# A change to a kernel

A Trainium2 kernel in Tile. Each change is traced through the code before it is run; then its result is given, and at the end why.

## The inputs

The reference program's inputs, by name, type and shape:

~~~text
x: float32 [3125, 256]
src: int32 [50000]
dst: int32 [50000]
edge_attr_64: float32 [50000, 64]
edge_type_16: int32 [50000]
edge_weight: float32 [50000]
edge_weight1: float32 [50000, 1]
node_type_100: int32 [3125]
node_vec1: float32 [3125, 1]
L0_gnn_weight: float32 [16, 256, 256]
L0_ffn_router_w: float32 [8, 256]
L0_ffn_w1: float32 [8, 256, 256]
L0_ffn_b1: float32 [8, 256]
L0_ffn_w2: float32 [8, 256, 256]
L0_ffn_b2: float32 [8, 256]
L1_gnn_embed_table: float32 [100, 256]
L1_gnn_W_dist: float32 [64, 256]
L1_gnn_b_dist: float32 [256]
L1_gnn_W_comb: float32 [512, 256]
L1_gnn_b_comb: float32 [256]
L1_ffn_attention_mask: float32 [8, 1, 1, 128]
L1_ffn_wr: float32 [256, 1]
L1_ffn_br: float32 [1]
L1_ffn_w1: float32 [256, 1024]
L1_ffn_b1: float32 [1024]
L1_ffn_w2: float32 [1024, 256]
L1_ffn_b2: float32 [256]
L2_gnn_W_self: float32 [256, 256]
L2_gnn_W_func: float32 [256, 256]
L2_gnn_W_att: float32 [1, 576]
L2_ffn_gate_w: float32 [256, 16]
L2_ffn_gate_b: float32 [16]
L2_ffn_w1: float32 [16, 256, 512]
L2_ffn_b1: float32 [16, 512]
L2_ffn_w2: float32 [16, 512, 256]
L2_ffn_b2: float32 [16, 256]
L2_ffn_gamma: float32 [256]
L2_ffn_beta: float32 [256]
L3_gnn_W_proj: float32 [256, 256]
L3_gnn_b_proj: float32 [256]
L3_gnn_W_l: float32 [256, 256]
L3_gnn_b_l: float32 [256]
L3_gnn_W_r: float32 [256, 256]
L3_gnn_gamma: float32 [256]
L3_gnn_beta: float32 [256]
L3_ffn_gamma: float32 [256]
L3_ffn_beta: float32 [256]
L3_ffn_Wr: float32 [256, 8]
L3_ffn_br: float32 [8]
L3_ffn_W1: float32 [8, 256, 512]
L3_ffn_b1: float32 [8, 512]
L3_ffn_W2: float32 [8, 512, 256]
L3_ffn_b2: float32 [8, 256]
~~~

## The kernel

This version passes the check below. Parts that the changes do not touch are left out, as marked.

~~~python
import math
from contextlib import ExitStack, contextmanager
import concourse.bass as bass
import concourse.tile as tile
from concourse import mybir
from concourse._compat import with_exitstack
from concourse.masks import make_identity
F32 = mybir.dt.float32
BF16 = mybir.dt.bfloat16
I32 = mybir.dt.int32
AF = mybir.ActivationFunctionType
OP = mybir.AluOpType
AX = mybir.AxisListType
PSUM = bass.MemoryType.PSUM
DRAM = bass.MemoryType.DRAM
EN = mybir.EngineType
P = 128
N = 3125
NT = 25
NP = NT * P
NV = N - (NT - 1) * P
D = 256
# ... lines 23 to 29 stand in the diff
LN_EPS = 1e-5
GB = 4
GR_BUFS = 9
ROWS = 24
W_BUFS = 2
GT = 5
# ... lines 36 to 39 left out
KB = -(-KEEP // P)
TN = P
TV = NV
NX = NP
NW = 392
NE = NW * P
NG = NW // 8
# ... lines 47 to 52 stand in the diff
    n = min(E, (t + n) * P * E / N)
    most = n + 6 * math.sqrt(n * (1 - n / E))
    return min(NG, math.ceil((most / P + 1) / 8) + 1)
DONE = [groups_before(t, n) for t, n in FLOWS]
LAST = [8 * g - 9 if g < NG else NW - 2 for g in DONE]
SEGS = [g - 1 if g < NG else NG for g in DONE]
# ... lines 59 to 61 left out
V_X, V_N, V_Q, V_M = 0, D, 2 * D, 2 * D + 2
# ... lines 63 to 69 left out
def places(n, chunk):
    return n * chunk[2] * chunk[3]
Q_SRC, Q_DST, Q_EW = range(3)
RW = 4
PERIOD = 2 * P * E // (N * P)
BG_EVERY, BG_FIRST, BG_THEN, BG_LAST, ZEROS = 2, 27, range(100, 116), 300, 150
@with_exitstack
def tile_gnn_ffn(ctx: ExitStack, tc: tile.TileContext, a: dict, out: bass.AP):
    nc = tc.nc
    per = ctx.enter_context(tc.tile_pool(name="per", bufs=1))
    small = ctx.enter_context(tc.tile_pool(name="small", bufs=2))
    dram = ctx.enter_context(tc.tile_pool(name="dram", bufs=1, space=DRAM))
    ctx.enter_context(nc.allow_non_contiguous_dma(reason="layouts of small operands"))
    banks = {}
    @contextmanager
    def psums(**bufs):
        with tc.tile_pool(name="psum", bufs=1, space=PSUM) as p:
            before = dict(banks)
            banks["pool"], banks["bufs"] = p, bufs
            yield
            banks.update(before)
    def ps(tag, shape):
        return banks["pool"].tile(shape, F32, name=tag, tag=tag, bufs=banks["bufs"][tag])
    flip = [0]
    def evac(dst, src):
        flip[0] ^= 1
        if flip[0]:
            nc.scalar.copy(dst, src)
        else:
            nc.vector.tensor_copy(dst, src)
    def bcast(src, n, pool, name):
        t = pool.tile([P, n], F32, name=name)
        nc.sync.dma_start(t, bass.AP(tensor=src.tensor, offset=src.offset, ap=[[0, P], [1, n]]))
        return t
    def words(t):
        return t.rearrange("q e -> (q e)").rearrange("(i o) -> i o", o=1)
    def gather(dst, table, idx):
        return nc.gpsimd.indirect_dma_start(
            out=dst, out_offset=None, in_=table, in_offset=bass.IndirectOffsetOnAxis(ap=idx, axis=0))
    def put(table, idx, src):
        return nc.gpsimd.indirect_dma_start(
            out=table, out_offset=bass.IndirectOffsetOnAxis(ap=idx, axis=0), in_=src, in_offset=None)
    def scatter(table, idx, src, group):
        st = put(table, idx, src)
        tc.declare_no_dep(st.ins, group=group, reason="each row has one place")
        tc.add_to_no_dep_group(group, st.ins)
    ident = per.tile([P, P], F32, name="ident")
    ones = per.tile([P, P], F32, name="ones")
    upper = per.tile([P, P], F32, name="upper")
    iota_f = per.tile([P, P], F32, name="iota_f")
    iota_p = per.tile([P, 1], F32, name="iota_p")
# ... lines 121 to 135 left out
    ews = per.tile([EP, ET], F32, name="ews")
    srcf = per.tile([EP, ET], F32, name="srcf")
    def flat(v):
        return v.rearrange("(p t) -> p t", p=EP)
    nc.gpsimd.memset(ones, 1.0)
    make_identity(nc, ident)
    nc.gpsimd.iota(iota_f, pattern=[[1, P]], base=0, channel_multiplier=0,
                   allow_small_or_imprecise_dtypes=True)
    nc.gpsimd.iota(iota_p, pattern=[[0, 1]], base=0, channel_multiplier=1,
                   allow_small_or_imprecise_dtypes=True)
    nc.gpsimd.affine_select(out=upper, in_=ones, compare_op=OP.is_gt, fill=0.0, base=0,
                            pattern=[[1, P]], channel_multiplier=-1)
# ... lines 148 to 151 left out
    nc.vector.tensor_single_scalar(valid, iota_p, float(NV), op=OP.is_lt)
    def rsq_steps(s, key, v, n, pool, pre="rs_", bufs=2):
        m = v.shape[0]
        ve = pool.tile([P, n], F32, name=f"{pre}v{n}", bufs=bufs)[:m]
        r = pool.tile([P, n], F32, name=f"{pre}r{n}", bufs=bufs)[:m]
        q = pool.tile([P, n], F32, name=f"{pre}q{n}", bufs=bufs)[:m]
        s[key] = r
        nc.vector.tensor_scalar_add(ve, v, LN_EPS)
        yield
        nc.vector.tensor_scalar(q.bitcast(I32), ve.bitcast(I32), 1, None, op0=OP.arith_shift_right)
        yield
        nc.vector.tensor_scalar(r.bitcast(I32), q.bitcast(I32), -1.0, float(0x5F3759DF), op0=OP.mult, op1=OP.add)
        yield
        for _ in range(3):
            nc.vector.scalar_tensor_tensor(q, r, -0.5, r, op0=OP.mult, op1=OP.mult)
            yield
            nc.vector.tensor_tensor(q, q, ve, op=OP.mult)
            yield
            nc.vector.scalar_tensor_tensor(r, q, 1.5, r, op0=OP.add, op1=OP.mult)
            yield
    def rsqrt(v, n, pool=small, bufs=2):
        s = {}
        for _ in rsq_steps(s, "r", v, n, pool, bufs=bufs):
            pass
        return s["r"]
    def ln(dst, src, n, gamma=None, beta=None):
        m = src.shape[0]
        st = small.tile([P, n, 6], F32, name=f"ln_st{n}")[:m]
        mv = small.tile([P, n, 2], F32, name=f"ln_mv{n}")[:m]
# ... lines 181 to 184 left out
        for t in range(n):
            nc.vector.tensor_scalar(dst[:, t, :], src[:, t, :], mv[:, t, 0:1], r[:, t : t + 1],
                                    op0=OP.subtract, op1=OP.mult)
            if gamma is not None:
                nc.vector.tensor_mul(dst[:, t, :], dst[:, t, :], gamma)
                nc.vector.tensor_add(dst[:, t, :], dst[:, t, :], beta)
    def groups(g):
        return [(t, min(g, NT - t)) for t in range(0, NT, g)]
    def transpose(dst, src, n, copy=evac):
        for k in range(2):
            pt = ps("tp", [P, n, P])
            for i in range(n):
                nc.tensor.transpose(pt[:, i, :], src[:, i, k * P : (k + 1) * P], ident)
            copy(dst[:, k, :].rearrange("p (i j) -> p i j", j=P), pt)
# ... lines 199 to 203 left out
    def top2_steps(lg, nt, n, pool, comb, res, pre=""):
        h = lg.shape[0]
        io = iota_f[:h, :n].unsqueeze(1).to_broadcast([h, nt, n])
        m = [pool.tile([P, nt], F32, name=f"{pre}t2_m{i}_{nt}")[:h] for i in range(2)]
        oh = [pool.tile([P, nt, n], F32, name=f"{pre}t2_o{i}_{nt}")[:h] for i in range(2)]
        w = pool.tile([P, nt, n], F32, name=f"{pre}t2_w_{nt}")[:h]
        ix = pool.tile([P, nt], F32, name=f"{pre}t2_ix_{nt}")[:h]
        def full(x):
            return x.unsqueeze(2).to_broadcast([h, nt, n])
        for i in range(2):
            nc.vector.tensor_reduce(m[i], lg, axis=AX.X, op=OP.max)
# ... lines 215 to 219 left out
            nc.vector.tensor_reduce(ix, w, axis=AX.X, op=OP.min)
            yield
            nc.vector.tensor_tensor(oh[i], io, full(ix), op=OP.is_equal)
            yield
            if i == 0:
                nc.vector.scalar_tensor_tensor(lg, oh[0], -BIG, lg, op0=OP.mult, op1=OP.add)
# ... lines 226 to 236 left out
        nc.vector.tensor_tensor(comb, oh[0], full(s), op=OP.mult)
        yield
        nc.vector.tensor_tensor(w, oh[1], full(d), op=OP.mult)
# ... lines 240 to 242 left out
        res["oh"], res["w"] = oh, (s, d)
    def top2(lg, nt, n, pool, comb):
        res = {}
        for _ in top2_steps(lg, nt, n, pool, comb, res):
            pass
        return res["oh"], res["w"]
    rec2 = dram.tile([E + P, 2], F32, name="rec2")
    dsr = dram.tile([EP + 1, ET], F32, name="dsr")
    tabt = dram.tile([NP * 16, 2 * D], F32, name="tabt")
    part0 = dram.tile([RB, D], F32, name="part0")
    part1 = dram.tile([FRONT + RB, D], F32, name="part1")
    tabr = dram.tile([NP, VW], F32, name="tabr")
    tab2 = dram.tile([NP, ZW], F32, name="tab2")
# ... lines 256 to 265 stand in the diff
        nc.vector.scalar_tensor_tensor(lof, hif, -128.0, dstf, op0=OP.mult, op1=OP.add)
        return hif, lof, dstf
    def onehots(eb, hif, lof, b):
        oh = eb.tile([EP, BT, 32], BF16, name="e_oh")
        ol = eb.tile([EP, BT, P], BF16, name="e_ol")
        s = slice(b * BT, (b + 1) * BT)
        nc.vector.tensor_tensor(oh, iota_f[:EP, :32].unsqueeze(1).to_broadcast([EP, BT, 32]),
                                hif[:, s].unsqueeze(2).to_broadcast([EP, BT, 32]), op=OP.is_equal)
        nc.vector.tensor_tensor(ol, iota_f[:EP, :].unsqueeze(1).to_broadcast([EP, BT, P]),
                                lof[:, s].unsqueeze(2).to_broadcast([EP, BT, P]), op=OP.is_equal)
        return oh, ol
    def before_nodes(pool, eb, hif, lof, pre):
        pc = ps("acc", [32, P])
        for b in range(ET // BT):
            oh, ol = onehots(eb, hif, lof, b)
            for i in range(BT):
                j = b * BT + i
                nc.tensor.matmul(pc, oh[:, i, :], ol[:, i, :], start=(j == 0), stop=(j == ET - 1))
        degr = pool.tile([32, P], F32, name=pre + "degr")
        deg = pool.tile([P, 32], F32, name=pre + "deg")
        beg = pool.tile([P, 32], F32, name=pre + "beg")
        tot = pool.tile([P, 32], F32, name=pre + "tot")
        run = pool.tile([P, 32], F32, name=pre + "run")
        nc.vector.tensor_copy(degr, pc)
        pt = ps("tp", [P, 32])
        nc.tensor.transpose(pt, degr, ident[:32, :32])
        nc.vector.tensor_copy(deg, pt)
        pb = ps("tp", [P, 2, 32])
        nc.tensor.matmul(pb[:, 0, :], upper, deg, start=True, stop=True)
        nc.tensor.matmul(pb[:, 1, :], ones, deg, start=True, stop=True)
        nc.vector.tensor_copy(tot, pb[:, 1, :])
        nc.vector.tensor_tensor_scan(run, ones[:, :32], tot, 0.0, op0=OP.mult, op1=OP.add)
        nc.vector.tensor_sub(run, run, tot)
        nc.vector.tensor_tensor(beg, run, pb[:, 0, :], op=OP.add)
        return beg
    w1st = ctx.enter_context(ExitStack())
    wb = w1st.enter_context(tc.tile_pool(name="wb", bufs=1))
# ... lines 303 to 305 left out
    wd = wb.tile([P, D], F32, name="w_d")
    bd = wb.tile([P, D], F32, name="w_bd")
    X0 = wb.tile([P, NT, D], F32, name="n_x")
    nrmW = wb.tile([P, NW], F32, name="e_nrm")
    codeW = wb.tile([P, NW], I32, name="e_code")
    dstW = wb.tile([P, NW], F32, name="e_dst")
# ... lines 312 to 328 stand in the diff
    def load_x(t, n):
        nc.sync.dma_start(X0[:, t : t + n, :], rows_of(a["x"], t, n))
    def load_rel(engine, k, r, n):
        engine.dma_start(wrel[:, k, r : r + n], a["L0_gnn_weight"][r : r + n, k * P : (k + 1) * P, :].rearrange("r p o -> p r o"))
# ... lines 333 to 354 stand in the diff
    def flat_row(i, n):
        return trow[i].rearrange("p t d -> p (t d)")[:, :n]
    def species(t):
# ... lines 358 to 443 stand in the diff
    def flatb():
        return bank().rearrange("p i d -> p (i d)")
    def tp(width):
        return flatb()[:, :width]
    class Search:
        def __init__(self, pool, bufs, m, node, begin, pre):
            self.pool, self.bufs, self.m, self.node, self.begin, self.pre = pool, bufs, m, node, begin, pre
            self.row = pool.tile([P, NT], F32, name=pre + "row")
            self.rowi = pool.tile([P, NT], I32, name=pre + "rowi")
            self.rows = {}
        def heads(self, t):
            junk = self.bufs.tile([P, EP], F32, name="q_heads")
            nc.vector.tensor_scalar(junk, first, self.node[:, t : t + 1], None, op0=OP.is_lt, op1=OP.add,
                                    accum_out=self.row[:, t : t + 1])
        def places(self, s):
            row = self.row[:, s]
            nc.vector.tensor_scalar(row, row, 1.0, None, op0=OP.max)
            nc.vector.tensor_copy(self.rowi[:, s], row)
            nc.vector.tensor_scalar(row, row, float(ET), -float(ET), op0=OP.mult, op1=OP.add)
        def fetch(self, t):
            self.rows[t] = self.bufs.tile([P, ET], F32, name="q_rows", bufs=3)
            gather(self.rows[t][: self.m], dsr, self.rowi[: self.m, t : t + 1])
        def count(self, t):
            r = self.rows.pop(t)
            m = self.m
            nc.vector.tensor_scalar(r[:m], r[:m], self.node[:m, t : t + 1], None, op0=OP.is_lt, op1=OP.add,
                                    accum_out=self.begin[:m, t : t + 1])
# ... lines 471 to 488 stand in the diff
        yield
    xn_of, xt_of = {}, {}
    def normed(t):
        r, b = scale.pop(t)
        xn_of[t] = pp.tile([P, D], F32, name="n_xn", bufs=2)
        nc.scalar.activation(xn_of[t], X0[:, t, :], AF.Identity, bias=b, scale=r)
    def flipped(t):
        xn = xn_of.pop(t)
        pt = bank()
        for k in range(2):
            nc.tensor.transpose(pt[:, 0, k * P : (k + 1) * P], xn[:, k * P : (k + 1) * P], ident)
        xt_of[t] = pp.tile([P, 2, P], F32, name="n_xt", bufs=2)
        nc.scalar.copy(xt_of[t].rearrange("p k c -> p (k c)"), pt[:, 0, :])
    tabv = tabt.rearrange("(n r) d -> n (r d)", r=16)
    stage = {}
    def chunk(c, pool):
        t, i = divmod(c, 8)
        if i % 2 == 0:
            o = stage[0] = pool.tile([P, 4, 2, D], F32, name="n_tst", bufs=4)
            e = trow[t // 5][:, t % 5, :].unsqueeze(1).to_broadcast([P, 4, D])
            if i % 4:
                nc.scalar.copy(o[:, :, 1, :], e)
            else:
                nc.vector.tensor_copy(o[:, :, 1, :], e)
        pt = ps("t", [P, 2, D])
        for k in range(2):
            nc.tensor.matmul(pt.rearrange("p r d -> p (r d)"), xt_of[t][:, k, :],
                             wrel[:, k, 2 * i : 2 * i + 2, :].rearrange("p r d -> p (r d)"), start=(k == 0), stop=(k == 1))
        o = i % 2 * 2
        nc.scalar.copy(stage[0][:, o : o + 2, 0, :], pt)
        if i % 2:
            nc.sync.dma_start(tabv[t * P : (t + 1) * P, (i - 1) * 4 * D : (i + 1) * 4 * D], stage[0].rearrange("p r h d -> p (r h d)"))
        if i == 1 and t + 1 < NT:
# ... lines 522 to 528 stand in the diff
        nc.sync.dma_start(dsr[1:, :], dstf)
        nc.sync.dma_start(dsr[:1, :], none)
        yield
        low = pp.tile([P, NW], I32, name="e_lowi")
        nc.vector.tensor_scalar(low, dstw, 31, None, op0=OP.bitwise_and)
        nc.vector.tensor_copy(lowW, low)
        yield
        lt = pp.tile([P, NW], F32, name="e_lt")
        ci = pp.tile([P, NW], I32, name="e_ci")
        nc.vector.tensor_single_scalar(lt, wgtw, CUTOFF, op=OP.is_lt)
        nc.vector.tensor_scalar(ci, wgtw, 1.0 / (2 * CUTOFF), None, op0=OP.mult)
        yield
        stt(cutW, ci, -2 * CUTOFF, wgtw, op0=OP.mult, op1=OP.add)
        nc.scalar.activation(cutW, cutW, AF.Abs)
        nc.scalar.activation(cutW, cutW, AF.Sin, bias=half_pi, scale=-math.pi / CUTOFF)
        yield
        nc.vector.tensor_scalar(cutW, cutW, 1.0, 0.5, op0=OP.add, op1=OP.mult)
        nc.vector.tensor_mul(cutW, cutW, lt)
        yield
        stt(codeW, srcw, 16.0, typw, op0=OP.mult, op1=OP.add)
        nc.vector.tensor_copy(dstW, dstw)
        yield
        nc.vector.tensor_copy(srcf, srci)
        pf = tp(EP)
        nc.tensor.transpose(pf, dstf[:, 0:1].to_broadcast([EP, P]), ident[:EP, :EP])
        nc.vector.tensor_copy(first, pf)
        yield
    def late_weights(pool, w):
        def loads(name, dst, src):
            w[name] = dst
            nc.sync.dma_start(dst, src)
# ... lines 560 to 562 left out
        def same(src, n):
            return bass.AP(tensor=src.tensor, offset=src.offset, ap=[[0, P], [1, n]])
# ... lines 565 to 577 left out
        for i in range(2):
            loads(f"aw{i}", pool.tile([P, D], F32, name=f"w_aw{i}", bufs=1), same(a["L2_gnn_W_att"][:, i * D : (i + 1) * D], D))
        loads("wr", pool.tile([P, D], F32, name="w_wr", bufs=1), same(a["L1_ffn_wr"], D))
        yield
    def first_zeros():
        nc.sync.dma_start(rec2[E:, :], zero[:, :2])
        for c in range(0, VW, ET):
            n = min(ET, VW - c)
# ... lines 586 to 588 left out
        for x, y in zip(xg2 + xg3, yg2 + yg3):
            w = y.shape[0] // P * D
            v = x[: y.shape[0], :].rearrange("(p r) d -> p (r d)", p=P)
            for c in range(0, w, ET):
                nc.sync.dma_start(v[:, c : min(w, c + ET)], zero[:, : min(w, c + ET) - c])
# ... lines 594 to 599 left out
    def all_edges(pt, ep):
        with tc.If(nc.values_load(bad_i[:1, :1], min_val=0, max_val=1) > 0):
            if True:
                iw = ep.tile([P, 2 * D], F32, name="at", bufs=1)[:, :NW]
                nc.gpsimd.iota(iw, pattern=[[1, NW]], base=0, channel_multiplier=0, allow_small_or_imprecise_dtypes=True)
                of = ep.tile([65, 1], F32, name="o_of")
                oi = ep.tile([65, 1], I32, name="o_oi")
                nc.vector.tensor_scalar(of, iota_p[:65], float(NE), None, op0=OP.mult)
                at = ep.tile([P, 1], F32, name="o_at")
                nc.vector.memset(at, 0.0)
                wd65 = ep.tile([P, D], F32, name="junk", bufs=1)[:65]
                nc.sync.dma_start(wd65[0:1, :], a["L1_gnn_b_dist"])
                nc.sync.dma_start(wd65[1:65, :], a["L1_gnn_W_dist"])
                codew = wb.tile([P, 4 * P], F32, name="f", bufs=F_BUFS)[:, :NW]
                nc.vector.tensor_copy(codew, codeW)
                sums = dram.tile([NP, 2 * D], F32, name="sums")
                v = sums.rearrange("(p r) d -> p (r d)", p=P)
                w = 2 * NT * D
                for c in range(0, w, ET):
                    nc.sync.dma_start(v[:, c : min(w, c + ET)], zero[:, : min(ET, w - c)])
                with tc.For_i(0, NW, 1):
                    col = ep.tile([P, 4], F32, name="o_col")
                    junk = ep.tile([P, NW], BF16, name="o_junk")
                    for i, v in enumerate((codew, dstW, nrmW, cutW)):
                        stt(junk, iw, at, v, op0=OP.is_equal, op1=OP.mult, accum_out=col[:, i : i + 1])
# ... lines 625 to 627 left out
                    ix = ep.tile([P, 4], I32, name="o_ix")
                    nc.vector.tensor_copy(ix[:, 1:2], col[:, 0:1])
                    nc.vector.tensor_copy(ix[:, 2:3], col[:, 1:2])
                    row = ep.tile([P, 2, D], F32, name="xn0", bufs=1)
                    xe = ep.tile([P, 2, D], F32, name="ag", bufs=1)
                    ft = ep.tile([65, P], F32, name="o_ft")
                    gather(row.rearrange("p i d -> p (i d)"), tabt, ix[:, 1:2])
                    gather(ft, words(a["attr_t"]), oi)
                    nc.tensor.matmul(pt[:, 0, :], ft, wd65, start=True, stop=True)
                    stt(xe[:, 0, :], pt[:, 0, :], col[:, 3:4], row[:, 1, :], op0=OP.mult, op1=OP.mult)
                    nc.vector.tensor_scalar(xe[:, 1, :], row[:, 0, :], col[:, 2:3], None, op0=OP.mult)
                    same = ep.tile([P, P], F32, name="o_same")
                    nc.tensor.transpose(pt[:, 0, :P], col[:, 1:2].to_broadcast([P, P]), ident)
                    nc.vector.tensor_scalar(same, pt[:, 0, :P], col[:, 1:2], None, op0=OP.is_equal)
                    nc.tensor.matmul(pt.rearrange("p i d -> p (i d)"), same, xe.rearrange("p i d -> p (i d)"), start=True, stop=True)
                    old = ep.tile([P, 2, D], F32, name="xn2", bufs=1)
                    gather(old.rearrange("p i d -> p (i d)"), sums, ix[:, 2:3])
                    nc.vector.tensor_add(old, old, pt)
                    put(sums, ix[:, 2:3], old.rearrange("p i d -> p (i d)"))
                for t in range(NT):
                    old = ep.tile([P, 2, D], F32, name="xn2", bufs=1)
                    nc.sync.dma_start(old.rearrange("p i d -> p (i d)"), sums[t * P : (t + 1) * P, :])
# ... lines 650 to 672 stand in the diff
        with tc.tile_pool(name="eb", bufs=2) as eb, psums(agg=1, pw=2, w=5):
            stage_two(eb, sh, (step for part in (by_degree(sh, w), records(sh)) for step in part), late_weights(sh, w), w)
    def stage_two(eb, sh, bg, loads, w):
        pairs = NW // 2
        rows, feats, hots, biased, bodies = {}, {}, {}, [], (part0, part1[FRONT:, :])
        def fetch_rows(k):
# ... lines 679 to 683 left out
        def fetch_feats(g):
            if g < NG:
                feats[g] = wb.tile([P, 4 * P], F32, name="f", bufs=F_BUFS)
                nc.sync.dma_start(feats[g], a["attr_2"][:, 4 * P * g : 4 * P * (g + 1)])
        def make_hots(g):
            if g < NG:
                s = hots[g] = [sh.tile([P, 8, 32], F32, name=f"s{i}", bufs=2) for i in range(2)]
                c = slice(8 * g, 8 * g + 8)
                nc.vector.tensor_tensor(s[1], iota_f[:, :32].unsqueeze(1).to_broadcast([P, 8, 32]),
                                        lowW[:, c].unsqueeze(2).to_broadcast([P, 8, 32]), op=OP.is_equal)
                for i, by in enumerate((nrmW, cutW)):
                    nc.vector.tensor_tensor(s[i], s[1], by[:, c].unsqueeze(2).to_broadcast([P, 8, 32]), op=OP.mult)
        def bias():
            for _ in range(2):
                pw = ps("pw", [P, 2, D])
                nc.scalar.copy(pw, bd.unsqueeze(1).to_broadcast([P, 2, D]))
                biased.append(pw)
        def four(k):
            f = feats[k // 4]
            for h in range(2):
                for b in range(2):
                    o, half = (k % 4 + h) * P, slice(64 * b, 64 * b + 64)
                    nc.tensor.matmul(biased[b][:, h, :], f[half, o : o + P], wd[half, :], start=False,
                                     stop=True, skip_group_check=True)
# ... lines 708 to 710 left out
        def add_up(g, i):
            s, pa = hots[g][i], ps("agg", [P, 2, D])
            part = bodies[i][g * SEG : (g + 1) * SEG, :]
            past = bodies[i][(g - 1) * SEG : g * SEG, :]
            for h in range(2):
                for j in range(4):
                    nc.tensor.matmul(pa[32 * j : 32 * j + 32, h, :], s[:, 2 * j + h, :],
                                     rows[4 * g + 2 * (j // 2) + h][:, j % 2, i * D : (i + 1) * D], start=True,
                                     stop=True, skip_group_check=True)
            o = sh.tile([P, 2 * D], F32, name="p_out", bufs=3)
            nc.scalar.copy(o, pa.rearrange("p h d -> p (h d)"))
            v = part.rearrange("(l w) d -> l w d", w=9)
# ... lines 723 to 734 left out
        def load_p(q, i):
            part = (part0, part1)[i][: FRONT * i + SEGS[q] * SEG, :]
# ... lines 737 to 745 left out
        def norm_steps(q, src, pre, put_):
# ... lines 747 to 749 left out
            mv = eb.tile([P, 2, 2], F32, name=pre + "mv", bufs=1)[:h]
# ... lines 751 to 758 left out
            nm = eb.tile([P, 2], F32, name=pre + "nm", bufs=1)[:h, :n]
# ... lines 760 to 835 left out
        def combine(q):
# ... lines 837 to 845 left out
            at = eb.tile([P, 2, 2 * P], F32, name="at", bufs=1)
# ... lines 847 to 877 left out
            for i in range(n):
                junk = eb.tile([P, D], F32, name="junk", bufs=1)
                t = FLOWS[q][0] + i
                hh = rows_in(t)
                stt(junk[:hh], v[:hh, i, V_M:], 1.0, w["wr"][:hh], op0=OP.mult, op1=OP.mult,
                    accum_out=wt[:hh, t : t + 1])
# ... lines 884 to 908 left out
        class Flow:
# ... lines 910 to 912 left out
            def step(self, slot, older, fast):
# ... lines 914 to 984 left out
        for _ in bg:
            pass
        for _ in zeros_:
            pass
    begI_of, kept = [], {}
    def ranks(sh):
        node = wb.tile([P, NT], F32, name="k_node")
        nc.vector.tensor_scalar(node, iota_f[:, :NT], float(P), iota_p, op0=OP.mult, op1=OP.add)
        beg = wb.tile([P, NT + 1], F32, name="k_beg")
# ... lines 994 to 1022 left out
        cnt = wb.tile([P, 4], F32, name="p_cnt")
# ... lines 1024 to 1050 left out
        nc.tensor.matmul(pk, ones, cnt, start=True, stop=True)
        bad = wb.tile([P, 1], F32, name="p_bad")
        good = wb.tile([P, 1], F32, name="p_good")
        nc.vector.tensor_reduce(bad, pk, axis=AX.X, op=OP.max)
# ... lines 1055 to 1076 left out
        kept.update(node=node, deg=deg, beg=beg)
    def degrees(sh):
        deg = kept["deg"]
        key = wb.tile([P, NT], F32, name="k_key")
        nc.vector.tensor_scalar(key, deg, 127.0, -1.0, op0=OP.min, op1=OP.mult)
        nc.vector.tensor_scalar_add(key, key, 127.0)
        def chosen(t, sh):
            s = sh.tile([P, P], F32, name="k_sel")
            nc.vector.tensor_scalar(s, iota_f, key[:, t : t + 1], None, op0=OP.is_equal)
            return s
        cum = wb.tile([P, P], F32, name="k_cum")
        nc.vector.memset(cum, 0.0)
        for t in range(NT):
            nc.vector.tensor_add(cum, cum, chosen(t, sh))
            if t % 2:
                yield
        pk = tp(P)
        nc.tensor.matmul(pk, ones, cum, start=True, stop=True)
        tot = wb.tile([P, P], F32, name="k_tot")
        base = wb.tile([P, P], F32, name="k_base")
        nc.vector.tensor_copy(tot, pk)
        nc.vector.tensor_tensor_scan(base, ones, tot, 0.0, op0=OP.mult, op1=OP.add)
        nc.vector.tensor_sub(base, base, tot)
        prev = wb.tile([P, P], F32, name="k_prev")
        nc.vector.memset(prev, 0.0)
        nc.vector.tensor_copy(prev[:1, :], base[:1, :])
        yield
        kept.update(prev=prev, chosen=chosen)
    def by_degree(sh, w):
        node, deg, beg = kept["node"], kept["deg"], kept["beg"]
# ... lines 1107 to 1117 left out
        for i in range(2):
            for k in range(2):
                junk = sh.tile([P, D], F32, name="w_junk", bufs=1)
# ... lines 1121 to 1145 left out
        for t0 in range(0, NT, 5):
# ... lines 1147 to 1160 left out
    def scores():
        pool = kept["pool"]
        a3 = bcast(a["L2_gnn_W_att"][:, 2 * D :], 64, wb, "b_a3")
        attr = a["edge_attr_64"].rearrange("(p t) d -> p t d", p=EP)
        rect = kept["rect"] = wb.tile([EP, ET, 2], F32, name="b_rect")
        nc.vector.tensor_copy(rect[:, :, 0], srcf)
        ats = {}
        def part(b):
            if b < ET:
                ats[b] = pool.tile([EP, AB, 64], F32, name="b_at", bufs=AHEAD + 1)
                for p in (slice(0, EP // 16 * 16), slice(EP // 16 * 16, EP)):
                    nc.sync.dma_start(ats[b][p], attr[p, b : b + AB, :])
        for b in range(0, AHEAD * AB, AB):
            part(b)
            if b % (2 * AB):
                yield
        for b in range(0, ET, AB):
            old = ats.pop(b)
            nc.vector.tensor_tensor(old, old, a3[:EP].unsqueeze(1).to_broadcast([EP, AB, 64]), op=OP.mult)
            nc.vector.tensor_reduce(rect[:, b : b + AB, 1], old, axis=AX.X, op=OP.add)
            part(b + AHEAD * AB)
            yield
    def records(sh):
# ... lines 1184 to 1212 left out
        nc.vector.tensor_reduce(mx, mo, axis=AX.X, op=OP.max)
# ... lines 1214 to 1226 left out
        at = pool.tile([P, NT], F32, name="rb_at")
# ... lines 1228 to 1242 left out
    with tc.tile_pool(name="f1", bufs=1) as fp, tc.tile_pool(name="f1b", bufs=2) as fb, psums(mm=3, y=3, tp=2):
# ... lines 1244 to 1252 left out
            pt = ps("tp", [P, n])
# ... lines 1254 to 1256 left out
        junk = fp.tile([P, NT], F32, name="f_junk")
# ... lines 1258 to 1261 left out
        nc.vector.tensor_scalar(junk, wtb, 0.0, None, op0=OP.is_ge, op1=OP.add, accum_out=c1)
# ... lines 1263 to 1267 left out
        nc.gpsimd.iota(digit, pattern=[[1, 16]], base=0, channel_multiplier=0)
        thr = fp.tile([P, 1], I32, name="f_thr")
        for sh in range(28, -1, -4):
# ... lines 1271 to 1276 left out
            cnt = fp.tile([P, 16], F32, name="f_cnt")
# ... lines 1278 to 1281 left out
            nc.vector.tensor_scalar(pick16[:, :n], total(cnt[:, :n], n, "f_t"), kk, None, op0=OP.is_ge, op1=OP.add,
                                    accum_out=c1)
# ... lines 1284 to 1298 left out
        with tc.If(tie > 0):
            with tc.tile_pool(name="f1t", bufs=1) as tp_:
                row = tp_.tile([P, NX], F32, name="f_row")
# ... lines 1302 to 1309 left out
                    pt = ps("tp", [P, P])
                    nc.tensor.transpose(pt, wtb[:, t : t + 1].to_broadcast([P, P]), ident)
                    nc.vector.tensor_copy(row[:, t * TN : (t + 1) * TN], pt[:, :TN])
                for t in range(NT):
                    w_ = wtb[:, t : t + 1]
                    nc.vector.tensor_scalar(less, row[:, :N], w_, None, op0=OP.is_gt, op1=OP.add,
                                            accum_out=cn[:, t, 0:1])
# ... lines 1317 to 1323 left out
        pm = ps("tp", [P, 2, NT])
# ... lines 1325 to 1332 left out
        hii = fp.tile([P, NT], I32, name="f_hii")
        hi = fp.tile([P, NT], F32, name="f_hi")
        nc.vector.tensor_copy(hii, inc)
        nc.vector.tensor_scalar(hii, hii, 7, None, op0=OP.arith_shift_right)
# ... lines 1337 to 1342 left out
        oh = fp.tile([P, NT, KB], F32, name="f_oh")
# ... lines 1344 to 1346 left out
        nc.vector.tensor_tensor(oh, oh, pick.unsqueeze(2).to_broadcast([P, NT, KB]), op=OP.mult)
# ... lines 1348 to 1365 left out
                ph = ps("mm", [P, n * P])
# ... lines 1367 to 1407 left out
    XX = np_.tile([P, NT, V_Q + 2], F32, name="XX")
    X, XN = XX[:, :, V_X : V_X + D], XX[:, :, V_N : V_N + D]
    ACC = np_.tile([P, NT, D], F32, name="ACC")
    xi = np_.tile([P, NT], I32, name="xi")
    def turned(dst, src, scale=None, bias=None):
        m = src.shape[0]
        pt = ps("tp", [P, 512])[:, : 2 * P].rearrange("p (k c) -> p k c", k=2)
# ... lines 1415 to 1443 left out
    class Plan:
# ... lines 1445 to 1461 left out
        def run(self, until=None, rings=()):
            while self.chains:
# ... lines 1464 to 1466 left out
                for c in self.chains:
                    engines, us, needs = c[3]
# ... lines 1469 to 1478 left out
                start, _, engine, c = min((b for b in best if b[0] <= first + 0.05), key=lambda b: (b[3][0], b[3][1], b[0], b[1]))
# ... lines 1480 to 1497 left out
    def turned_steps(TP, dst, src, f, us, scale=None, bias=None, which=("ACT",)):
# ... lines 1499 to 1501 left out
        pt = ps("tp", [P, 512])[:, : 2 * P].rearrange("p (k c) -> p k c", k=2)
# ... lines 1503 to 1508 left out
                (nc.vector.tensor_copy if plan[0].on == "DVE" else nc.scalar.copy)(dst, pt[:, :, :m])
# ... lines 1510 to 1518 left out
    def norm_steps(dst, src, n, pool, pre, ready, twice=False, which=("ACT",)):
        st = pool.tile([P, GT, 6], F32, name=pre + "st", bufs=1)
        mv = pool.tile([P, GT, 2], F32, name=pre + "mv", bufs=1)
        nm = pool.tile([P, GT], F32, name=pre + "nm", bufs=1)
# ... lines 1523 to 1553 left out
                xf = yield from turned_steps(R["tp"], xt, src[:, i, :], ready[i], us, *args, **kw)
# ... lines 1555 to 1568 left out
    class Experts:
        def __init__(self, key, n, act, chunks, pool, xg, yg, scale=None, bias=None):
# ... lines 1571 to 1588 left out
            self.pos = pool.tile([P, 2, NT], I32, name="ro_pos")
# ... lines 1590 to 1603 left out
        def route(self, c, t0, g, lg, f, residual, R, pre="ro_"):
# ... lines 1605 to 1611 left out
            oh, wts = res["oh"], res["w"]
# ... lines 1613 to 1638 left out
            mx, q, pf = small_("mx", [1]), small_("q", [2, GT])[:, :, :g], small_("pf", [2, GT])[:, :, :g]
# ... lines 1640 to 1681 left out
                pt = ps("tp", [P, 512])[:n, :P]
# ... lines 1683 to 1730 left out
        def run(self, c, R):
            pool, (_, _, m, k) = self.pool, self.chunks[c]
            cols = m * k
# ... lines 1734 to 1742 left out
                    pt = ps("tp", [P, 512])
# ... lines 1744 to 1765 left out
                    ph = ps("mm", [P, 512])[:, :cols]
# ... lines 1767 to 1792 left out
        def rest(self, tiles):
            n, pool = self.n, self.pool
            pt = ps("tp", [P, 512])
# ... lines 1796 to 1801 left out
            with tc.If(nc.values_load(ovi[:1, :1], min_val=0, max_val=1) > 0):
                ec = pool.tile([P, 1], F32, name="ro_ec")
                nc.vector.memset(ec, 0.0)
                with tc.For_i(0, n, 1):
                    row = pool.tile([P, 1], I32, name="ro_row")
# ... lines 1807 to 1820 left out
                            ph = ps("mm", [P, 512])[:, :P]
# ... lines 1822 to 1848 left out
    with tc.tile_pool(name="g2", bufs=2) as gp, \
            tc.tile_pool(name="w2", bufs=1) as wp, psums(tp=2, mm=2, y=1, u=2, pu=1):
# ... lines 1851 to 1922 left out
        def attend():
            for t in order2:
# ... lines 1925 to 1927 left out
                f = yield from turned_steps(R["tp"], xt, xn, xin[t], 0.36)
# ... lines 1929 to 1937 left out
                nm = gp.tile([P, 1], F32, name="g_nm")
# ... lines 1939 to 1984 left out
        def table3(tiles, pre, before, after):
            yield None, 0.0, (before,)
            t0, g = tiles[0], len(tiles)
# ... lines 1988 to 2001 left out
                f = yield from turned_steps(R["tp"], xt, XN[:, t, :], ready[i], 0.36, which=("ACT", "DVE"))
# ... lines 2003 to 2018 left out
        with tc.manual_schedule(engines={EN.PE, EN.DVE, EN.Activation, EN.Pool, EN.SP}):
# ... lines 2020 to 2039 left out
    with tc.tile_pool(name="w3", bufs=1) as wp:
# ... lines 2041 to 2047 left out
        with tc.tile_pool(name="g3", bufs=2) as gp, psums(tp=3, mm=4):
# ... lines 2049 to 2083 left out
                        py = ps("mm", [P, P])
# ... lines 2085 to 2092 left out
        mv = wp.tile([P, 2, 2], F32, name="c_mv")
# ... lines 2094 to 2097 left out
        nm = wp.tile([P, 2], F32, name="c_nm")
        stt(nm, mv[:, :, 0], -1.0, ga, op0=OP.mult, op1=OP.mult)
        nc.vector.tensor_add(be, be, nm)
        with tc.tile_pool(name="f3", bufs=1) as fp, psums(tp=2, mm=2, y=2, u=2):
# ... lines 2102 to 2213 left out
~~~

## The check

Each version is built for the chip and then run in the instruction-level simulator with its race detector on. The run must end, and the outputs must be finite and agree with the reference within bounds. A version can fail by a data race, a semaphore race, a deadlock, NaN or inf, wrong values, a read of memory that it has not written, or a refusal by the build. The simulator fills memory that was never written with NaN and refuses most reads of bytes that still belong to an earlier tile. Tile gives a tile its slot at its first write; tiles of one tag take their slots in the order in which the code first writes them, while other ready work may be reordered; a deadlock over slots is found when the kernel is built.

## Change 1, to the kernel above

~~~diff
--- before.py
+++ after.py
@@ -23,7 +23,7 @@
 E = 50000
 EP = 125
 ET = 400
-BT = 8
+BT = 4
 CUTOFF = 5.0
 BIG = 1e30
 LOWEST = -3.4e38
@@ -47,6 +47,7 @@
 SEG = 32 * 9
 RB = NG * SEG
 FRONT = NP + P
+LEAD = 16
 G_PAIRS, F_BUFS = 9, 4
 FLOWS = [(0, 1)] + [(t, 2) for t in range(1, NT, 2)]
 def groups_before(t, n):
@@ -256,10 +257,10 @@
     xg2, yg2, xg3, yg3 = ([dram.tile([places(n, c) + (k[0] == "x") * 2 * P * (c[1] - c[0]), D], F32, name=f"{k}_{i}") for i, c in enumerate(ch)]
                           for k, n, ch in (("xg2", 16, CH2), ("yg2", 16, CH2), ("xg3", 8, CH3), ("yg3", 8, CH3)))
     def split(pool, dsti, pre):
-        hii = pool.tile([EP, ET], I32, name=pre + "hii")
-        hif = pool.tile([EP, ET], F32, name=pre + "hif")
-        lof = pool.tile([EP, ET], F32, name=pre + "lof")
-        dstf = pool.tile([EP, ET], F32, name=pre + "dstf")
+        hii = wb.tile([P, 4 * P], F32, name="f", bufs=F_BUFS)[:EP, :ET].bitcast(I32)
+        hif = wb.tile([P, 4 * P], F32, name="f", bufs=F_BUFS)[:EP, :ET]
+        lof = wb.tile([P, 4 * P], F32, name="f", bufs=F_BUFS)[:EP, :ET]
+        dstf = wb.tile([P, 4 * P], F32, name="f", bufs=F_BUFS)[:EP, :ET]
         nc.vector.tensor_scalar(hii, dsti, 7, None, op0=OP.arith_shift_right)
         nc.vector.tensor_copy(hif, hii)
         nc.vector.tensor_copy(dstf, dsti)
@@ -312,17 +313,10 @@
     lowW = wb.tile([P, NW], F32, name="e_low")
     cutW = wb.tile([P, NW], F32, name="e_cut")
     unsorted = wb.tile([P, 1], F32, name="unsorted")
+    order = ExitStack()
+    order.enter_context(tc.manual_schedule(engines={EN.PE, EN.DVE, EN.Activation, EN.Pool, EN.SP}))
     prest = w1st.enter_context(ExitStack())
     pp = prest.enter_context(tc.tile_pool(name="pre", bufs=1))
-    dsti = pp.tile([EP, ET], I32, name="dsti")
-    nc.sync.dma_start(dsti, flat(a["dst"]))
-    d1 = pp.tile([EP, ET], I32, name="fl_d1")
-    nc.sync.dma_start(d1, flat(a["dst_n"]))
-    junk = pp.tile([EP, ET], F32, name="fl_junk")
-    cnt = pp.tile([EP, 1], F32, name="fl_cnt")
-    uns_i = wb.tile([1, 1], I32, name="uns_i")
-    zi = pp.tile([P, NT], I32, name="l_z")
-    nc.scalar.dma_start(zi, a["node_type_100"])
     def rows_of(table, t, n):
         return table[t * P : (t + n) * P, :].rearrange("(t p) d -> p t d", p=P)
     nc.gpsimd.memset(X0[:, NT - 1, :], 0.0)
@@ -333,22 +327,32 @@
     def loaded(t, src):
         nc.sync.dma_start(t, src)
         return t
-    load_x(0, 5)
-    for r, n in ((0, 4), (4, 12)):
+    zi = pp.tile([P, NT], I32, name="l_z")
+    nc.scalar.dma_start(zi, a["node_type_100"])
+    load_x(0, 1)
+    for r, n in ((0, 2), (2, 14)):
         load_rel(nc.sync, 0, r, n)
         load_rel(nc.scalar, 1, r, n)
-    srci = loaded(pp.tile([EP, ET], I32, name="e_srci"), flat(a["src"]))
+        if r == 0:
+            load_x(1, 4)
+    dsti, d1, srci = (loaded(pp.tile([EP, ET], I32, name=n), flat(a[k]))
+                      for n, k in (("dsti", "dst"), ("fl_d1", "dst_n"), ("e_srci", "src")))
+    uns_i = wb.tile([1, 1], I32, name="uns_i")
     onceW = pp.tile([P, 4, NW], I32, name="e_once")
     typw, dstw, wgtw, srcw = onceW[:, 0, :], onceW[:, 1, :], onceW[:, 2, :].bitcast(F32), onceW[:, 3, :]
     def later_loads():
         load_x(5, 10)
+        yield
         loaded(nrmW, a["keep_w"])
         loaded(onceW.rearrange("p q w -> p (q w)"), a["once_w"])
+        yield
         load_x(15, 9)
         loaded(X0[:TV, NT - 1, :], a["x"][(NT - 1) * P :, :])
+        yield
         for i in range(2):
             loaded(wd[64 * i : 64 * i + 64, :], a["L1_gnn_W_dist"])
         loaded(bd, bass.AP(tensor=a["L1_gnn_b_dist"].tensor, offset=a["L1_gnn_b_dist"].offset, ap=[[0, P], [1, D]]))
+        yield
     none = pp.tile([1, ET], F32, name="e_none")
     nc.gpsimd.memset(none, -1.0)
     trow = [pp.tile([P, 5, D], F32, name=f"n_row{i}") for i in range(5)]
@@ -358,86 +362,87 @@
         gather(trow[t // 5][:, t % 5, :], a["L1_gnn_embed_table"], zi[:, t : t + 1])
     for t in range(5):
         species(t)
-    with psums(tp=1):
+    def order_test():
+        junk = wb.tile([P, 4 * P], F32, name="f", bufs=F_BUFS)[:EP, :ET]
+        cnt = pp.tile([EP, 1], F32, name="fl_cnt")
         nc.vector.scalar_tensor_tensor(junk, dsti, 0.0, d1, op0=OP.add, op1=OP.is_gt, accum_out=cnt)
-        pf = ps("tp", [P, 1])
+        pf = tp(1)
         nc.tensor.matmul(pf, ones[:EP, :], cnt, start=True, stop=True)
         nc.vector.tensor_scalar(unsorted, pf, 1.0, None, op0=OP.min)
         nc.vector.tensor_copy(uns_i, unsorted[:1, :])
-    uns = nc.values_load(uns_i[:1, :1], min_val=0, max_val=1)
-    with tc.If(uns > 0):
-        rec = dram.tile([E, RW], F32, name="rec")
-        with tc.tile_pool(name="srt", bufs=1) as ep, tc.tile_pool(name="srt2", bufs=2) as eb, \
-                psums(acc=1, mm=2, tp=1):
-            cols = ep.tile([EP, ET, RW], F32, name="s_cols")
-            lower = ep.tile([P, P], F32, name="lower")
-            nc.gpsimd.affine_select(out=lower, in_=ones, compare_op=OP.is_gt, fill=0.0, base=0,
-                                    pattern=[[-1, P]], channel_multiplier=1)
-            for v, q in ((srci, Q_SRC), (dsti, Q_DST)):
-                nc.vector.tensor_copy(cols[:, :, q], v)
-            for q in (Q_EW, RW - 1):
-                nc.vector.memset(cols[:, :, q], 0.0)
-            a3 = bcast(a["L2_gnn_W_att"][:, 2 * D :], 64, ep, "s_a3")
-            hif, lof, dstf = split(ep, dsti, "s_")
-            beg = before_nodes(ep, eb, hif, lof, "s_")
-            pt = ps("tp", [32, P])
-            nc.tensor.transpose(pt, beg, ident)
-            begr = ep.tile([32, P], F32, name="s_begr")
-            nc.vector.tensor_copy(begr, pt)
-            pc = ps("acc", [32, P])
-            cnt = eb.tile([32, P], F32, name="s_cnt")
-            nc.tensor.matmul(pc, ident[:32, :32], begr, start=True, stop=False, skip_group_check=True)
-            nc.scalar.copy(cnt, pc)
-            dstt = a["dst_t"]
-            attr = a["edge_attr_64"].rearrange("(p t) d -> p t d", p=EP)
-            for b in range(ET // BT):
-                s = slice(b * BT, (b + 1) * BT)
-                n = BT * EP
-                row = flat_row(1 + b % 2, n).bitcast(I32)
-                nc.sync.dma_start(row, bass.AP(tensor=dstt.tensor, offset=dstt.offset + b * n, ap=[[0, P], [1, n]]))
-                rhi = flat_row(3, n)[:32].bitcast(I32)
-                nc.vector.tensor_scalar(rhi, row[:32], 7, None, op0=OP.arith_shift_right)
-                oht = flat_row(4, n)[:32]
-                nc.vector.tensor_scalar(oht, rhi, iota_p[:32], None, op0=OP.is_equal)
-                oh, ol = onehots(eb, hif, lof, b)
-                before = eb.tile([EP, 2, BT], F32, name="s_before")
-                junk = eb.tile([EP, P], F32, name="s_junk")
-                for i in range(BT):
-                    j = b * BT + i
-                    e = slice(i * EP, (i + 1) * EP)
-                    pg = ps("mm", [EP, P])
-                    nc.tensor.matmul(pg, oht[:, e], cnt, start=True, stop=True)
-                    nc.vector.scalar_tensor_tensor(junk, iota_f[:EP, :], lof[:, j : j + 1], pg, op0=OP.is_equal,
-                                                   op1=OP.mult, accum_out=before[:, 0, i : i + 1])
-                    nc.vector.scalar_tensor_tensor(junk[:, :EP], row[:EP, e], dstf[:, j : j + 1], lower[:EP, :EP],
-                                                   op0=OP.is_equal, op1=OP.mult, accum_out=before[:, 1, i : i + 1])
-                    if j < ET - 1:
-                        nc.tensor.matmul(pc, oh[:, i, :], ol[:, i, :], start=False, stop=False,
-                                         skip_group_check=True)
-                        cnt = eb.tile([32, P], F32, name="s_cnt")
-                        nc.scalar.copy(cnt, pc)
-                pos = eb.tile([EP, BT], I32, name="s_pos")
-                nc.vector.tensor_tensor(pos, before[:, 0, :], before[:, 1, :], op=OP.add)
-                r = eb.tile([EP, BT, RW], F32, name="s_rec")
-                at = eb.tile([EP, BT, 64], F32, name="s_attr")
-                prod = eb.tile([EP, BT, 64], F32, name="s_prod", bufs=1)
-                nc.sync.dma_start(at, attr[:, s, :])
-                nc.vector.tensor_tensor(prod, at, a3[:EP].unsqueeze(1).to_broadcast([EP, BT, 64]), op=OP.mult)
-                nc.vector.tensor_copy(r, cols[:, s, :])
-                nc.vector.tensor_reduce(r[:, :, Q_EW], prod, axis=AX.X, op=OP.add)
-                for i in range(BT):
-                    scatter(rec, pos[:, i : i + 1], r[:, i, :], "records")
-            isrt = cols.rearrange("p t w -> p (t w)").rearrange("p (w t) -> p w t", w=RW)
-            recv = rec.rearrange("(p t) w -> p t w", p=EP)
-            for b in range(ET // BT):
-                s = slice(b * BT, (b + 1) * BT)
-                r = eb.tile([EP, BT, RW], F32, name="s_back")
-                nc.sync.dma_start(r, recv[:, s, :])
-                nc.vector.tensor_copy(isrt[:, :, s].rearrange("p q t -> p t q"), r)
-            for v, q in ((srci, Q_SRC), (dsti, Q_DST), (ews, Q_EW)):
-                nc.vector.tensor_copy(v, isrt[:, q, :])
-    order = ExitStack()
-    order.enter_context(tc.manual_schedule(engines={EN.PE, EN.DVE, EN.Activation, EN.Pool, EN.SP}))
+    def sort_edges():
+        uns = nc.values_load(uns_i[:1, :1], min_val=0, max_val=1)
+        with tc.If(uns > 0):
+            rec = dram.tile([E, RW], F32, name="rec")
+            with tc.tile_pool(name="srt", bufs=1) as ep, tc.tile_pool(name="srt2", bufs=2) as eb, \
+                    psums(acc=1, mm=1, tp=1):
+                cols = ep.tile([EP, ET, RW], F32, name="s_cols")
+                lower = ep.tile([P, P], F32, name="lower")
+                nc.gpsimd.affine_select(out=lower, in_=ones, compare_op=OP.is_gt, fill=0.0, base=0,
+                                        pattern=[[-1, P]], channel_multiplier=1)
+                for v, q in ((srci, Q_SRC), (dsti, Q_DST)):
+                    nc.vector.tensor_copy(cols[:, :, q], v)
+                for q in (Q_EW, RW - 1):
+                    nc.vector.memset(cols[:, :, q], 0.0)
+                a3 = bcast(a["L2_gnn_W_att"][:, 2 * D :], 64, ep, "s_a3")
+                hif, lof, dstf = split(ep, dsti, "s_")
+                beg = before_nodes(ep, eb, hif, lof, "s_")
+                pt = ps("tp", [32, P])
+                nc.tensor.transpose(pt, beg, ident)
+                begr = ep.tile([32, P], F32, name="s_begr")
+                nc.vector.tensor_copy(begr, pt)
+                pc = ps("acc", [32, P])
+                cnt = eb.tile([32, P], F32, name="s_cnt")
+                nc.tensor.matmul(pc, ident[:32, :32], begr, start=True, stop=False, skip_group_check=True)
+                nc.scalar.copy(cnt, pc)
+                dstt = a["dst_t"]
+                attr = a["edge_attr_64"].rearrange("(p t) d -> p t d", p=EP)
+                for b in range(ET // BT):
+                    s = slice(b * BT, (b + 1) * BT)
+                    n = BT * EP
+                    row = flat_row(1 + b % 2, n).bitcast(I32)
+                    nc.sync.dma_start(row, bass.AP(tensor=dstt.tensor, offset=dstt.offset + b * n, ap=[[0, P], [1, n]]))
+                    rhi = flat_row(3, n)[:32].bitcast(I32)
+                    nc.vector.tensor_scalar(rhi, row[:32], 7, None, op0=OP.arith_shift_right)
+                    oht = flat_row(4, n)[:32]
+                    nc.vector.tensor_scalar(oht, rhi, iota_p[:32], None, op0=OP.is_equal)
+                    oh, ol = onehots(eb, hif, lof, b)
+                    before = eb.tile([EP, 2, BT], F32, name="s_before")
+                    junk = eb.tile([EP, P], F32, name="s_junk")
+                    for i in range(BT):
+                        j = b * BT + i
+                        e = slice(i * EP, (i + 1) * EP)
+                        pg = ps("mm", [EP, P])
+                        nc.tensor.matmul(pg, oht[:, e], cnt, start=True, stop=True)
+                        nc.vector.scalar_tensor_tensor(junk, iota_f[:EP, :], lof[:, j : j + 1], pg, op0=OP.is_equal,
+                                                       op1=OP.mult, accum_out=before[:, 0, i : i + 1])
+                        nc.vector.scalar_tensor_tensor(junk[:, :EP], row[:EP, e], dstf[:, j : j + 1], lower[:EP, :EP],
+                                                       op0=OP.is_equal, op1=OP.mult, accum_out=before[:, 1, i : i + 1])
+                        if j < ET - 1:
+                            nc.tensor.matmul(pc, oh[:, i, :], ol[:, i, :], start=False, stop=False,
+                                             skip_group_check=True)
+                            cnt = eb.tile([32, P], F32, name="s_cnt")
+                            nc.scalar.copy(cnt, pc)
+                    pos = eb.tile([EP, BT], I32, name="s_pos")
+                    nc.vector.tensor_tensor(pos, before[:, 0, :], before[:, 1, :], op=OP.add)
+                    r = eb.tile([EP, BT, RW], F32, name="s_rec")
+                    at = eb.tile([EP, BT, 64], F32, name="s_attr")
+                    prod = eb.tile([EP, BT, 64], F32, name="s_prod", bufs=1)
+                    nc.sync.dma_start(at, attr[:, s, :])
+                    nc.vector.tensor_tensor(prod, at, a3[:EP].unsqueeze(1).to_broadcast([EP, BT, 64]), op=OP.mult)
+                    nc.vector.tensor_copy(r, cols[:, s, :])
+                    nc.vector.tensor_reduce(r[:, :, Q_EW], prod, axis=AX.X, op=OP.add)
+                    for i in range(BT):
+                        scatter(rec, pos[:, i : i + 1], r[:, i, :], "records")
+                isrt = cols.rearrange("p t w -> p (t w)").rearrange("p (w t) -> p w t", w=RW)
+                recv = rec.rearrange("(p t) w -> p t w", p=EP)
+                for b in range(ET // BT):
+                    s = slice(b * BT, (b + 1) * BT)
+                    r = eb.tile([EP, BT, RW], F32, name="s_back")
+                    nc.sync.dma_start(r, recv[:, s, :])
+                    nc.vector.tensor_copy(isrt[:, :, s].rearrange("p q t -> p t q"), r)
+                for v, q in ((srci, Q_SRC), (dsti, Q_DST), (ews, Q_EW)):
+                    nc.vector.tensor_copy(v, isrt[:, q, :])
     first = wb.tile([P, EP], F32, name="first")
     def bank():
         return ps("w", [P, 2, D])
@@ -471,18 +476,17 @@
             nc.vector.tensor_add(self.begin[:m, t : t + 1], self.begin[:m, t : t + 1], self.row[:m, t : t + 1])
     mv = wb.tile([P, NT, 2], F32, name="n_mv")
     scale = {}
-    def norm_group(i):
-        t0, t1 = 5 * i, 5 * i + 5
+    def norm_group(t0, t1):
         for t in range(t0, t1):
             st = wb.tile([P, 6], F32, name="n_st", bufs=2)
             nc.vector.bn_stats(st, X0[:, t, :])
             nc.vector.bn_aggr(mv[:, t, :], st)
             yield
         rs = {}
-        for k, _ in enumerate(rsq_steps(rs, "r", mv[:, t0:t1, 1], 5, wb, "n_", 5)):
+        for k, _ in enumerate(rsq_steps(rs, "r", mv[:, t0:t1, 1], t1 - t0, wb, "n_", 5)):
             if k % 4 == 3:
                 yield
-        nm = wb.tile([P, 5], F32, name="n_nm", bufs=5)
+        nm = wb.tile([P, 5], F32, name="n_nm", bufs=6)[:, : t1 - t0]
         stt(nm, mv[:, t0:t1, 0], -1.0, rs["r"], op0=OP.mult, op1=OP.mult)
         for t in range(t0, t1):
             scale[t] = rs["r"][:, t - t0 : t - t0 + 1], nm[:, t - t0 : t - t0 + 1]
@@ -522,7 +526,7 @@
             normed(t + 1)
         if i == 5 and t + 1 < NT:
             flipped(t + 1)
-    norms = (step for i in range(5) for step in norm_group(i))
+    norms = (step for t in ((0, 1), (1, 5), (5, 10), (10, 15), (15, 20), (20, 25)) for step in norm_group(*t))
     def fields():
         dstf = pp.tile([EP, ET], F32, name="e_dstf")
         nc.vector.tensor_copy(dstf, dsti)
@@ -650,23 +654,32 @@
                     nc.sync.dma_start(part1[t * P : (t + 1) * P, :], old[:, 0, :])
                     nc.vector.tensor_add(X0[:, t, :], X0[:, t, :], old[:, 1, :])
     def stage_one():
-        later_loads()
-        for t in range(5, NT):
-            species(t)
-        for _ in range(9):
-            next(norms)
-        bg = None
-        with tc.tile_pool(name="ea", bufs=1) as ea, psums(t=4, w=3):
-            kept["pool"] = ea
-            bg = (step for part in (fields(), ranks(ea), degrees(ea), scores()) for step in part)
+        later = later_loads()
+        with psums(t=3, w=2):
+            for _ in range(5):
+                next(norms)
             normed(0)
             flipped(0)
-            for c in range(8 * NT):
-                chunk(c, ea)
-                next(norms, None)
-                if c >= 6:
+            for c in range(LEAD):
+                chunk(c, pp)
+                for _ in range(1 if c else 8):
+                    next(norms, None)
+                if c % 2:
+                    next(later, None)
+                if c == 9:
+                    order_test()
+            assert next(later, None) is None
+            sort_edges()
+            for t in range(5, NT):
+                species(t)
+            with tc.tile_pool(name="ea", bufs=1) as ea:
+                kept["pool"] = ea
+                bg = (step for part in (fields(), ranks(ea), degrees(ea), scores()) for step in part)
+                for c in range(LEAD, 8 * NT):
+                    chunk(c, pp)
+                    next(norms, None)
                     next(bg, None)
-            assert next(bg, None) is None
+                assert next(bg, None) is None
         prest.close()
         sh = w1st.enter_context(tc.tile_pool(name="sh", bufs=2))
         w = {}
~~~

### Trace

1. Hunks in order.
 - `BT` 8→4: shapes of `e_oh`, `e_ol`, `s_*`, and the trip count `ET // BT` = 100.
 - `LEAD = 16`: a new constant for chunk counts.
 - `split`: four tiles move from the caller's pool to `wb` tag `"f"` (4 slots of 2048 B).
 - `manual_schedule` is entered earlier, before `prest`.
 - Loads are reordered: `load_x(0, 1)`, then `load_x(1, 4)`; `dsti`, `fl_d1`, `e_srci` come later. `later_loads` becomes a generator with four yields.
 - The order test becomes `order_test`, with junk in tag `"f"` and PSUM from `tp(1)`, tag `"w"`. The sort becomes `sort_edges`, with `psums(acc=1, mm=1, tp=1)`.
 - `norm_group(t0, t1)` takes variable sizes, and `n_nm` has 6 slots. `norms` has groups (0,1), (1,5), (5,10), and so on.
 - `stage_one`: `psums(t=3, w=2)`, a lead of 16 chunks from `pp`, then the sort, then `ea`.

2. Does `BT` = 4 keep the indices whole? 400/4 = 100 batches. `n = BT*EP` = 500, and a `flat_row` has 5·256 = 1280 words. `before_nodes` sets `start` at j = 0 and `stop` at j = 399, where b = 99, i = 3. The shapes agree.

3. Can tag `"f"` run out in `split`? `order_test` takes one slot for `junk`, last accessed by the `scalar_tensor_tensor`. `split` then needs `hii`, `hif`, `dstf`, `lof`, first written in that order. Three free slots serve the first three, and `lof` takes the slot that `junk` released long before. Nothing in `junk`'s release waits on the sort. Width 400 fits in 512, and `bitcast(I32)` keeps 4 bytes per word.

4. Do the PSUM banks fit with the sort nested inside? `t` and `w` tiles are [P,2,256] F32, 2048 B, a bank each: 3+2 = 5. The sort adds acc, mm, tp = 3, making 8, exactly the eight banks per partition that the Trainium skill's PSUM page gives. `psums` saves `before` and restores it, so after the sort `ps("t")` goes to the outer pool again.

5. Does the sort destroy `trow` data still in use? It writes `flat_row(1..4)`. The lead covers c = 0..15, so t = 0 and 1, both of which read `trow[0]`. `species(5..24)` are called after `sort_edges()`. No live row is overwritten.

6. Is `stage[0]` left open across the `If`? The last lead chunk is c = 15, i = 7, odd, so its `dma_start` is issued there. c = 16 begins t = 2 with i = 0 and a new tile. `xt_of[2]` was made at c = 13 by `flipped(2)`. It lies in `pp` under a tag of its own, `n_xt`, which the sort does not touch.

7. Is the scale ready when `normed` is called? One group of n tiles yields n times in the tile loop. `rsq_steps` yields 3 + 9 = 12 times, so k = 3, 7, 11 give 3 more, and the closing `yield` gives 1.
 - (0,1): 1+3+1 = 5. The loop `for _ in range(5): next(norms)` reaches exactly the final yield, with `scale[0]` set before `normed(0)`.
 - (1,5): 4+3+1 = 8. At c = 0, `range(1 if c else 8)` takes exactly these 8, so `scale[1..4]` exist.
 - c = 1 calls `normed(1)`, which pops `scale[1]`. The KeyError suspicion is answered by those counts.

8. Are the bytes of X0 loaded before `bn_stats` reads them? Before `stage_one`, the code issues `load_x(0, 1)` and `load_x(1, 4)`, covering tiles 0 to 4, and a memset of `X0[:, NT - 1, :]`, tile 24. Creating `later = later_loads()` runs nothing, since the function now contains `yield`; the former version ran `later_loads()` whole before any norm.
 - c = 0: 8 norm steps, reading tiles 1 to 4, all loaded. `c % 2` is 0, so no step of `later`.
 - c = 1: first `chunk(1, pp)`, then one `next(norms, None)`. The (1,5) generator stood at its last yield, so it ends here. Group (5,10) starts and issues `nc.vector.bn_stats(st, X0[:, t, :])` with t = 5. Only afterwards does `if c % 2: next(later, None)` run, and its first statement is `load_x(5, 10)`.
 So the read of `X0[:, 5, :]` precedes in code the first write of those bytes.

9. Could something else order or fill it? Dependencies follow the order in which instructions are traced, so the later load is held behind the read as a write-after-read, not the reverse. Manual scheduling fixes the engines' code order as well. `X0` already owns its slot through the tile 0 load, so no slot rule stops the read. No printed line writes `X0[:, 5, :]` earlier, and `X0` is in `wb`, opened before `pp`, with no printed earlier tile over it. The bytes are therefore unwritten and hold the simulator's NaN.

10. How far does it reach? Tile 5 only. At c = 2, t = 6 is read after `load_x(5, 10)`, which covers 5..14. Group (10,15) starts at c = 10. Group (15,20) starts at c = 19, after `load_x(15, 9)` at c = 5. Tile 5's `mv` would be NaN, then `rs["r"]` for that column, then `scale[5]`, used by `normed(5)` at c = 33 and flowing into `tabt`. The root remains the read itself.

11. Remaining places. `later` yields at c = 1, 3, 5, 7 and ends at c = 9, so the assert holds. `order_test` at c = 9 reads `dsti` and `d1`, loaded up front, and writes `uns_i` before `sort_edges` loads it. `n_nm` has 6 slots for 6 groups. The `n_` rsqrt tiles are named by n, so sizes 1, 4 and 5 have separate tags. The space total cannot be formed from the printed lines; `n_tst` moves from `ea` to `pp`, so the `ea` phase does not grow through it.

12. Weighing. The banks, tags and sort scratch close. The read of `X0[:, 5, :]` at c = 1 before `load_x(5, 10)` is certain on every schedule, since the code order fixes it. The forecast is a failure by a read of memory never written; NaN appearing downstream would be its consequence and is the second candidate. A build refusal over space cannot be ruled out but nothing printed points to it.

Verdict before the run: it reads memory that it has not written, or goes out of bounds (chance of passing: 5 in 100).

### Result

The version read memory that it had not written, or went out of bounds.

~~~text
RuntimeError: Attempt to read data for sbuf tensor n_x_123 (id: 31) accessed memory that's uninitialized
~~~

## Trying a fix

Step 8 found this fault. The message's `n_x_123` is `X0`, named `n_x`; the unwritten bytes are those of `X0[:, 5, :]`, whose `load_x(5, 10)` must precede c = 1. Stepping `later` on even chunks issues it at c = 0, with no norm count changed.

~~~diff
--- before.py
+++ after.py
@@ -665,5 +665,5 @@
                 for _ in range(1 if c else 8):
                     next(norms, None)
-                if c % 2:
+                if c % 2 == 0:
                     next(later, None)
                 if c == 9:
~~~

At c = 0 the eight norm steps read only tiles 1 to 4, and then `load_x(5, 10)` is issued, before tile 5 is read at c = 1. Tiles 15 to 24 arrive at c = 4, and tile 15 is first read at c = 19. The generator ends at c = 8, so the assert holds. No tile or bank is added. The remaining risk is a second fault, in the sort or in left-out lines, that the early stop hid. Chance of passing: 86 in 100.

The patched version passed the check.

The run confirms that issuing `load_x(5, 10)` at c = 0 suffices in the simulator; the patched version was not run on a chip. The patch cures the fault and keeps the staged loads, each step of which now comes one chunk earlier. The cause's "must precede c = 1" is too strict: the load has only to precede the norm step within c = 1.

## Why change 1 failed

The order in which the code issues accesses decides which depends on which: a load issued after a read waits for that read instead of supplying it. This follows from the dependency tracking that step 9 states, and the failing run agrees with it. Before the change, a plain `later_loads()` stood at the top of `stage_one`, ahead of every norm.

A chip would be harmed too (not run): by the code, `scale[5]` would be computed from leftover SBUF bytes and used by `normed(5)`.

The trace in hindsight. The forecast was right. Step 8 decided it, by counting generator yields against the `c % 2` test, and step 10's limit to tile 5 also holds. Step 11 left the space total open because of left-out lines; the failing run got as far as a simulated read, so the build did not refuse that version, and the patched version passed with the same tiles.

To carry over. When a function of loads becomes a generator advanced beside a generator of compute steps, count both sides' yields, including the step that ends one group and enters the next, and check that each load is issued before the first read of its slice.
